# A change to a kernel

A Trainium2 kernel in raw Bass for eight cores. Each change is traced through the code before it is run; then its result is given, and at the end why.

## The inputs

From the reference program:

~~~python
kernel_name = 'mk_seq_preln_d1_jaxref_1024_f81518'
def setup_inputs(seed: int = 0):
    np.random.seed(seed)
    _w = jnp.asarray
    def _L0_attn_setup():
        import jax, jax.numpy as jnp
        import numpy as np
        EPS = 1e-08
        key = jax.random.key(seed)
        k0, k1, k2, k3 = jax.random.split(key, 4)
        B, S, D = (8, 2048, 1024)
        scale = 1.0 / np.sqrt(D)
        x = jax.random.normal(k0, (B, S, D), dtype=jnp.float32)
        Wq = jax.random.normal(k1, (D, D), dtype=jnp.float32) * scale
        Wk = jax.random.normal(k2, (D, D), dtype=jnp.float32) * scale
        Wv = jax.random.normal(k3, (D, D), dtype=jnp.float32) * scale
        return {'x': x, 'Wq': Wq, 'Wk': Wk, 'Wv': Wv}
    _L0_attn_in = _L0_attn_setup()
    def _L0_ffn_setup():
        import jax, jax.numpy as jnp
        import numpy as np
        BLOCK = 16
        _GRID = jnp.array([0.0, 0.5, 1.0, 1.5, 2.0, 3.0, 4.0, 6.0], dtype=jnp.float32)
        _MID = jnp.array([0.25, 0.75, 1.25, 1.75, 2.5, 3.5, 5.0], dtype=jnp.float32)
        def fp4_quant_dequant(x):
            shape = x.shape
            xb = x.reshape(shape[:-1] + (shape[-1] // BLOCK, BLOCK))
            scale = jnp.max(jnp.abs(xb), axis=-1, keepdims=True) / 6.0
            scale = jnp.maximum(scale, jnp.float32(1e-12))
            xn = xb / scale
            idx = jnp.searchsorted(_MID, jnp.abs(xn))
            q = _GRID[idx] * jnp.sign(xn) * scale
            return q.reshape(shape)
        def fp4_linear(x, w):
            xq = fp4_quant_dequant(x)
            wq = fp4_quant_dequant(w)
            return jnp.einsum('bsk,nk->bsn', xq, wq)
        key = jax.random.key(seed)
        k1, k2, k3, k4 = jax.random.split(key, 4)
        H, I = (1024, 2816)
        x = jax.random.normal(k1, (4, 4096, H), dtype=jnp.float32)
        w_gate = jax.random.normal(k2, (I, H), dtype=jnp.float32) * 0.02
        w_up = jax.random.normal(k3, (I, H), dtype=jnp.float32) * 0.02
        w_down = jax.random.normal(k4, (H, I), dtype=jnp.float32) * 0.02
        return {'x': x, 'w_gate': w_gate, 'w_up': w_up, 'w_down': w_down}
    _L0_ffn_in = _L0_ffn_setup()
    _d = {
        "L0_attn_x": _L0_attn_in["x"],
        "L0_attn_Wq": _L0_attn_in["Wq"],
        "L0_attn_Wk": _L0_attn_in["Wk"],
        "L0_attn_Wv": _L0_attn_in["Wv"],
        "L0_ffn_w_gate": _L0_ffn_in["w_gate"],
        "L0_ffn_w_up": _L0_ffn_in["w_up"],
        "L0_ffn_w_down": _L0_ffn_in["w_down"],
    }
    _x0 = _d["L0_attn_x"]
    _d["L0_attn_x"] = jax.random.normal(jax.random.fold_in(jax.random.key(seed), 1), (32, 2048, 1024), dtype=_x0.dtype)
    del _x0
    return _d
~~~

## The kernel

This version passes the check below. Parts that the changes do not touch are left out, as marked.

~~~python
import numpy as np
import ml_dtypes
import contextlib
import concourse.bass as bass
import concourse.mybir as mybir
from concourse.bass_utils import run_bass_kernel_spmd
dt = mybir.dt
F32, F16, I16 = dt.float32, dt.float16, dt.int16
ALU = mybir.AluOpType
ACT = mybir.ActivationFunctionType
AX = mybir.AxisListType
D = 1024
DFF = 2816
NCORES = 8
_c = np.float64(np.pi) / 512.0
PI_HI = float(np.float32(_c))
PI_LO = float(np.float32(_c - np.float64(np.float32(_c))))
SCALE_UP = 16384.0
ACT_CONSTS = [1e-8]
INV_N2 = 2.0 / 1024.0
_CONST_CACHE = {}
def host_consts():
# ... lines 23 to 31 left out
    MF = np.concatenate([mc, ms[:, 1:512]], axis=1).astype(np.int16)
    t = np.arange(128)
    U = (t[:, None] <= t[None, :]).astype(np.float16)
    _CONST_CACHE.update(MF=MF, U=U)
    return _CONST_CACHE
def build(nb, seq):
    NT = nb * (seq // 128)
    NCH = seq // 128
    rows = nb * seq
    nc = bass.Bass("TRN2", target_bir_lowering=False)
    h_x = nc.dram_tensor("x", [rows, D], F32, kind="ExternalInput").ap()
    h_wq = nc.dram_tensor("wq", [D, D], F32, kind="ExternalInput").ap()
    h_wk = nc.dram_tensor("wk", [D, D], F32, kind="ExternalInput").ap()
    h_wv = nc.dram_tensor("wv", [D, D], F32, kind="ExternalInput").ap()
    h_wg = nc.dram_tensor("wg", [DFF, D], F32, kind="ExternalInput").ap()
    h_wu = nc.dram_tensor("wu", [DFF, D], F32, kind="ExternalInput").ap()
    h_wd = nc.dram_tensor("wd", [D, DFF], F32, kind="ExternalInput").ap()
    h_mf = nc.dram_tensor("mf", [D, D], I16, kind="ExternalInput").ap()
    h_u = nc.dram_tensor("u", [128, 128], F16, kind="ExternalInput").ap()
    h_out = nc.dram_tensor("out", [rows, D], F32, kind="ExternalOutput").ap()
    h_x2 = nc.dram_tensor("x2spill", [rows, D], F32, kind="Internal").ap()
    h_wuT = nc.dram_tensor("wuT", [128, 8 * DFF], F16, kind="Internal").ap()
    h_wdT = nc.dram_tensor("wdT", [128, 22 * D], F16, kind="Internal").ap()
    es = contextlib.ExitStack()
    SB = lambda n, s, d=F32: es.enter_context(nc.sbuf_tensor(n, s, d))
    SEM = lambda n: es.enter_context(nc.semaphore(n))
# ... lines 58 to 63 left out
    NXA = 6
    NQ = 2
# ... lines 66 to 85 left out
    PSA = [es.enter_context(nc.psum_tensor(f"psa{i}", [128, D], F32)) for i in range(3)]
    PSD = es.enter_context(nc.psum_tensor("psd", [128, D], F32))
    with contextlib.ExitStack() as scope1:
        S1 = lambda n, s, d=F32: scope1.enter_context(nc.sbuf_tensor(n, s, d))
# ... lines 90 to 93 left out
    with contextlib.ExitStack() as scopeA:
        SA = lambda n, s, d=F32: scopeA.enter_context(nc.sbuf_tensor(n, s, d))
        G16 = {k: SA(f"g16_{k}", [128, 8 * D], F16) for k in "kqv"}
        A16 = SA("a16", [128, 8 * D], F16)
        x_sb = [SA(f"x_{i}", [128, D]) for i in range(NXA)]
# ... lines 99 to 105 left out
        with contextlib.ExitStack() as scopeP:
            SP_ = lambda n, s, d=F32: scopeP.enter_context(nc.sbuf_tensor(n, s, d))
# ... lines 108 to 120 left out
    WuT = SB2("wuT_sb", [128, 8 * DFF], F16)
    WdT = SB2("wdT_sb", [128, 22 * D], F16)
    NX = 5
# ... lines 124 to 134 left out
    JCH = [(o, min(512, DFF - o)) for o in range(0, DFF, 512)]
    SEC = [(0, 1024), (1024, 1024), (2048, 768)]
    NJ = len(JCH)
    jobs = [("u", i, 0, D) for i in range(22)] + [("g", i, 0, D) for i in range(22)]
    for i in range(8):
        for off in range(0, DFF, D):
            jobs.append(("d", i, off, min(D, DFF - off)))
    NW = len(jobs)
    h_wsrc = {"g": h_wg, "u": h_wu, "d": h_wd}
    NQST = [sum(1 for j in range(r, NW, 2) if jobs[j][0] != "g") for r in range(2)]
    NPRE = 8
    def jobs_of(i):
        if i < 0:
            return list(range(NPRE))
        return [NPRE + i] if NPRE + i < NW else []
    PRO = max(NT - 2, NW - NPRE + 2)
    NI = max(NT + 3, PRO + 3)
    s_const, s_u, s_ang, s_sin = map(SEM, ("const", "u", "ang", "sin"))
    s_mf = [SEM(f"mf{i}") for i in range(4)]
    s_wraw = [SEM(f"wraw{i}") for i in range(3)]
    s_w16, s_gpe, s_g, s_r16 = map(SEM, ("w16", "gpe", "g", "r16"))
    s_aT = SEM("aT")
    s_a = SEM("a")
    s_x = [SEM(f"xld{i}") for i in range(NXA)]
    s_st = [SEM(f"st{i}") for i in range(NXA)]
    s_bn, s_rs, s_xln, s_xa = map(SEM, ("bn", "rs", "xln", "xa"))
    s_xlT = [SEM(f"xlT{r}") for r in range(2)]
    s_k, s_q, s_v, s_cu, s_cr, s_inv = map(SEM, ("k", "q", "v", "cu", "cr", "inv"))
    s_ek, s_eq, s_ev, s_sq, s_ua, s_ch = map(SEM, ("ek", "eq", "ev", "sq", "ua", "ch"))
    s_un, s_z, s_w, s_x2 = map(SEM, ("un", "z", "w", "x2"))
# ... lines 165 to 169 left out
    s_wu = [SEM(f"wu{j}") for j in range(NJ)]
    s_wd = [SEM(f"wd{m}") for m in range(3)]
# ... lines 172 to 179 left out
    def b3(ap):
        return ap.rearrange("p (b k) -> p b k", k=16)
    def bc(ap, n):
        return ap.unsqueeze(2).broadcast_to((128, n, 16))
    def nst(j, r):
        return sum(1 for i in range(r, j, 2) if jobs[i][0] != "g")
    def quant_a(v, src, bm, sd, iv, dst, w, sem, base):
        nbk = w // 16
        v.tensor_reduce(bm[:, 0:nbk], b3(src), AX.X, ALU.max,
                        apply_absolute_value=True).then_inc(sem, 1)
        v.wait_ge(sem, base + 1)
        v.tensor_scalar(sd[:, 0:nbk], bm[:, 0:nbk], SCALE_UP / 6.0, SCALE_UP * 1e-12,
                        ALU.mult, ALU.max).then_inc(sem, 1)
        v.wait_ge(sem, base + 2)
        v.reciprocal(iv[:, 0:nbk], sd[:, 0:nbk]).then_inc(sem, 1)
        v.wait_ge(sem, base + 3)
        v.tensor_tensor(b3(dst), b3(src), bc(iv[:, 0:nbk], nbk), ALU.mult).then_inc(sem, 1)
    def quant_bits(v, n16, sem, base):
        bits = n16.bitcast(I16)
        v.wait_ge(sem, base + 4)
        v.tensor_scalar(bits, bits, 255.0, None, ALU.add).then_inc(sem, 1)
        v.wait_ge(sem, base + 5)
        v.tensor_scalar(bits, bits, -512, None, ALU.bitwise_and).then_inc(sem, 1)
    def quant_b(v, n16, sd, dst, w, sem, base):
        nbk = w // 16
        quant_bits(v, n16, sem, base)
        v.wait_ge(sem, base + 6)
        v.tensor_tensor(b3(dst), b3(n16), bc(sd[:, 0:nbk], nbk), ALU.mult).then_inc(sem, 1)
    def row(t):
        return t * 128
    def xrload(sp, t):
        if t >= NX:
            sp.wait_ge(s_out[t % NX], 16 * (t // NX))
        sp.wait_ge(s_st[t % NXA], 16 * (t // NXA + 1))
        sp.dma_start(xr[t % NX][:], h_x2[row(t):row(t) + 128, :]).then_inc(s_xr[t % NX], 16)
    def xqtr(sp, t):
        sp.wait_ge(s_xqz, 7 * t + 7)
        if t >= 2:
            sp.wait_ge(s_gu, NJ * (t - 1))
        sp.dma_start_transpose(xqT[t % 2][:], xq[t % 2][:]).then_inc(s_xqT[t % 2], 16)
    def wu_load(sp):
        for j, (o, w) in enumerate(JCH):
            sp.dma_start(WuT[:, 8 * o:8 * (o + w)], h_wuT[:, 8 * o:8 * (o + w)]).then_inc(s_wu[j], 16)
    def ffn_sync(sp):
        def hT(t, m):
            o, w = SEC[m]
            sp.wait_ge(s_hqz, 7 * (3 * t + m) + 7)
            if t >= 2:
                sp.wait_ge(s_dn, t - 1)
            sp.dma_start_transpose(hqT[t % 2][:, o // 128:(o + w) // 128, :],
                                   hq[(3 * t + m) % 2][:, 0:w]).then_inc(s_hqT[t % 2][m], 16)
        def wd_load():
            for m, (o, w) in enumerate(SEC):
                g0, g1 = o // 128, (o + w) // 128
                sp.dma_start(WdT[:, g0 * D:g1 * D], h_wdT[:, g0 * D:g1 * D]).then_inc(s_wd[m], 16)
        sp.wait_ge(s_inv, NT)
        for i in range(NXA):
            sp.wait_ge(s_st[i], 16 * len(range(i, NT, NXA)))
        wd_load()
        for t in range(NT):
            if t + 1 < NT:
                xqtr(sp, t + 1)
            if t + 3 < NT:
                xrload(sp, t + 3)
            hT(t, 0)
            hT(t, 1)
            hT(t, 2)
        for i in range(NX):
            n = len(range(i, NT, NX))
            if n:
                sp.wait_ge(s_out[i], 16 * n)
    def stats2(g, t):
        r = t % 2
        g.wait_ge(s_bn2, 3 * t + 3)
        if t >= 2:
            g.wait_ge(s_xf, t - 1)
        g.tensor_scalar(ve2[r][:], mv2[r][:, 1:2], 1e-5, None, ALU.add).then_inc(s_rs2, 1)
        g.wait_ge(s_rs2, 3 * t + 1)
        g.tensor_tensor(rs2[r][:], ve2[r][:], mhalf[:], ALU.pow).then_inc(s_rs2, 1)
        g.wait_ge(s_rs2, 3 * t + 2)
        g.tensor_scalar(nm2[r][:], mv2[r][:, 0:1], rs2[r][:], -1.0, ALU.mult,
                        ALU.mult).then_inc(s_rs2, 1)
    def ffn_gpsimd(g):
        def store(t):
            g.wait_ge(s_res, t + 1)
            g.dma_start(h_out[row(t):row(t) + 128, :], xr[t % NX][:]).then_inc(s_out[t % NX], 16)
        stats2(g, 1)
        for t in range(NT):
            if t >= 2:
                store(t - 2)
            if t + 2 < NT:
                stats2(g, t + 2)
        store(NT - 2)
        store(NT - 1)
    def xnorm(s, t):
        s.wait_ge(s_rs2, 3 * t + 3)
        if t >= 1:
            s.wait_ge(s_xqz, 7 * (t - 1) + 4)
        else:
            s.wait_ge(s_qz, 7 * NW)
        s.activation(xf[:], xr[t % NX][:], ACT.Identity, bias=nm2[t % 2][:],
                     scale=rs2[t % 2][:]).then_inc(s_xf, 1)
    def ffn_scalar(s):
        def silu(t, j):
            o, w = JCH[j]
            n = NJ * t + j
            s.wait_ge(s_gu, n + 1)
            if n >= 3:
                s.wait_ge(s_h, n - 2)
            s.activation(sil[n % 3][:, 0:w], PSF(n)[:, 0:w], ACT.Silu).then_inc(s_sil, 1)
        xnorm(s, 1)
        for t in range(NT):
            for j in range(NJ):
                silu(t, j)
                if j == 2 and t + 2 < NT:
                    xnorm(s, t + 2)
    def xstats(v, t):
        r = t % 2
        v.wait_ge(s_xr[t % NX], 16 * (t // NX + 1))
        if t >= 2:
            v.wait_ge(s_rs2, 3 * (t - 1))
        v.bn_stats(st2[r][:, 0:6], xr[t % NX][:, 0:512]).then_inc(s_bn2, 1)
        v.bn_stats(st2[r][:, 6:12], xr[t % NX][:, 512:1024]).then_inc(s_bn2, 1)
        v.wait_ge(s_bn2, 3 * t + 2)
        v.bn_aggr(mv2[r][:], st2[r][:]).then_inc(s_bn2, 1)
    def xquant_a(v, t):
        v.wait_ge(s_xf, t + 1)
        if t >= 1:
            v.wait_ge(s_xqz, 7 * t)
        quant_a(v, xf[:], xbm, xsd, xiv, xn[:], D, s_xqz, 7 * t)
    def xquant_b(v, t):
        if t >= 2:
            v.wait_ge(s_xqT[t % 2], 16 * (t // 2))
        elif t == 0:
            for r in range(2):
                v.wait_ge(s_qT[r], 16 * len(range(r, NW, 2)))
        quant_b(v, xn[:], xsd, xq[t % 2][:], D, s_xqz, 7 * t)
    def ffn_vector(v):
        def hmul(t, j):
            o, w = JCH[j]
            n = NJ * t + j
            m = j // 2
            v.wait_ge(s_sil, n + 1)
            if t >= 1:
                v.wait_ge(s_hqz, 7 * (3 * (t - 1) + m) + 4)
            v.tensor_tensor(hf[m][:, o - 1024 * m:o - 1024 * m + w], sil[n % 3][:, 0:w],
                            PSF(n)[:, 512:512 + w], ALU.mult).then_inc(s_h, 1)
        def hquant_a(t, m):
            o, w = SEC[m]
            n = 3 * t + m
            v.wait_ge(s_h, NJ * t + 2 * m + 2)
            if n >= 1:
                v.wait_ge(s_hqz, 7 * n)
            quant_a(v, hf[m][:, 0:w], hbm, hsd, hiv, hn[:, 0:w], w, s_hqz, 7 * n)
        def hquant_b(t, m):
            o, w = SEC[m]
            n = 3 * t + m
            if n >= 2:
                t2, m2 = divmod(n - 2, 3)
                v.wait_ge(s_hqT[t2 % 2][m2], 16 * (t2 // 2 + 1))
            quant_b(v, hn[:, 0:w], hsd, hq[n % 2][:, 0:w], w, s_hqz, 7 * n)
        def tail(t):
            v.wait_ge(s_dn, t + 1)
            v.tensor_tensor(xr[t % NX][:], xr[t % NX][:], PSD[:], ALU.add).then_inc(s_res, 1)
        xstats(v, 1)
        for t in range(NT):
            if t >= 2:
                tail(t - 2)
            if t + 1 < NT:
                xquant_a(v, t + 1)
            hmul(t, 0)
            if t + 1 < NT:
                xquant_b(v, t + 1)
            hmul(t, 1)
            if t + 2 < NT:
                xstats(v, t + 2)
            hmul(t, 2)
            hquant_a(t, 0)
            hmul(t, 3)
            hquant_b(t, 0)
            hmul(t, 4)
            hquant_a(t, 1)
            hmul(t, 5)
            hquant_b(t, 1)
            hquant_a(t, 2)
            hquant_b(t, 2)
        tail(NT - 2)
        tail(NT - 1)
    def PSF(n):
        return PSA[(n + NT + 2) % 3]
    def gu(pe, t, j):
        o, w = JCH[j]
        n = NJ * t + j
        r = t % 2
        if j == 0:
            pe.wait_ge(s_xqT[r], 16 * (t // 2 + 1))
        if t == 0:
            pe.wait_ge(s_wu[j], 16)
        if n < 3:
            pe.wait_ge(s_x2, NT - 2 + n)
        else:
            pe.wait_ge(s_h, n - 2)
        for kk in range(8):
            pe.matmul(PSF(n)[:, 0:w], xqT[r][:, kk, :],
                      WgT[:, kk * DFF + o: kk * DFF + o + w],
                      start=(kk == 0), stop=(kk == 7))
            mm = pe.matmul(PSF(n)[:, 512:512 + w], xqT[r][:, kk, :],
                           WuT[:, 8 * o + kk * w: 8 * o + (kk + 1) * w],
                           start=(kk == 0), stop=(kk == 7))
        mm.then_inc(s_gu, 1)
    def ffn_tensor(pe):
        def down(t):
            r = t % 2
            for m in range(3):
                pe.wait_ge(s_hqT[r][m], 16 * (t // 2 + 1))
                if t == 0:
                    pe.wait_ge(s_wd[m], 16)
            if t >= 1:
                pe.wait_ge(s_res, t)
            for gk in range(22):
                for hh in range(2):
                    mm = pe.matmul(PSD[:, hh * 512:(hh + 1) * 512], hqT[r][:, gk, :],
                                   WdT[:, gk * D + hh * 512: gk * D + (hh + 1) * 512],
                                   start=(gk == 0), stop=(gk == 21))
            mm.then_inc(s_dn, 1)
        for t in range(NT):
            for j in range(NJ):
                if t + j > 0 or PRO >= NT:
                    gu(pe, t, j)
            if t >= 1:
                down(t - 1)
        down(NT - 1)
    block = es.enter_context(nc.Block())
    def sync(sp):
        def xload(t):
            i = t % NXA
            if t >= NXA:
                sp.wait_ge(s_st[i], 16 * (t // NXA))
            sp.dma_start(x_sb[i][:], h_x[row(t):row(t) + 128, :]).then_inc(s_x[i], 16)
        def xlT(t):
            r = t % 2
            sp.wait_ge(s_xln, t + 1)
            if t >= 2:
                sp.wait_ge(s_v, t - 1)
            sp.dma_start_transpose(xlnT[r][:], xln[r][:]).then_inc(s_xlT[r], 16)
        def wTr(t):
            r = t % 2
            sp.wait_ge(s_w, 4 * t + 4)
            if t >= 2:
                sp.wait_ge(s_inv, t - 1)
            sp.dma_start_transpose(wT[r][:], w_s[r][:]).then_inc(s_wT[r], 16)
        def qload(j):
            m, i, off, wid = jobs[j]
            if j >= 2:
                sp.wait_ge(s_qz, 7 * (j - 2) + 4)
            sp.dma_start(qraw[j % 2][:, 0:wid],
                         h_wsrc[m][i * 128:(i + 1) * 128, off:off + wid]).then_inc(s_qld[j % 2], 16)
        def qtrans(j):
            m, i, off, wid = jobs[j]
            r = j % 2
            sp.wait_ge(s_qz, 7 * j + 7)
            if m == "g":
                dst = WgT[:].rearrange("p (k n) -> p k n", k=8)[:, :, i * 128:(i + 1) * 128]
            else:
                if nst(j, r) > 0:
                    sp.wait_ge(s_qst[r], 16 * nst(j, r))
                dst = qT[r][:, 0:wid // 128, :]
            sp.dma_start_transpose(dst, q16[r][:, 0:wid]).then_inc(s_qT[r], 16)
        def qstore(j):
            m, i, off, wid = jobs[j]
            r = j % 2
            if m == "g":
                return
            sp.wait_ge(s_qT[r], 16 * (j // 2 + 1))
            if m == "u":
                o, w = JCH[i * 128 // 512]
                c = i * 128 - o
                dst = h_wuT[:, 8 * o:8 * (o + w)].rearrange("p (k n) -> p k n", k=8)[:, :, c:c + 128]
            else:
                k0 = off // 128
                dst = h_wdT.rearrange("p (k n) -> p k n", k=22)[:, k0:k0 + wid // 128,
                                                                i * 128:(i + 1) * 128]
            sp.dma_start(dst, qT[r][:, 0:wid // 128, :]).then_inc(s_qst[r], 16)
        sp.dma_start(u16[:], h_u).then_inc(s_u, 16)
        for ki, h_w in enumerate((h_wk, h_wq, h_wv)):
# ... lines 465 to 469 left out
            if ki == 0:
# ... lines 471 to 473 left out
                for ec in range(8):
                    sp.dma_start_transpose(
                        A16[:].rearrange("p (k n) -> p k n", k=8)[:, :, ec * 128:(ec + 1) * 128],
                        F16b[:, ec * D:(ec + 1) * D]).then_inc(s_aT, 16)
        qload(0)
        qload(1)
        xlT(0)
        for j in range(NPRE):
            qtrans(j)
            qstore(j)
            qload(j + 2)
        sp.wait_ge(s_gpe, 24)
        prev = []
        for i in range(NI):
            if i + 2 < NT:
                xload(i + 2)
            if i == PRO - 1:
                for r in range(2):
                    sp.wait_ge(s_qst[r], 16 * NQST[r])
                xrload(sp, 0)
            cur = jobs_of(i)
            for j in prev:
                qtrans(j)
            if i + 1 < NT:
                xlT(i + 1)
            for j in prev:
                qstore(j)
            if i == PRO + 2:
                sp.wait_ge(s_v, NT)
                xrload(sp, 1)
                xrload(sp, 2)
                wu_load(sp)
                xqtr(sp, 0)
            if 1 <= i <= NT:
                wTr(i - 1)
            for j in cur:
                if j + 2 < NW:
                    qload(j + 2)
            prev = cur
        ffn_sync(sp)
    def gpsimd(g):
        for i, cv in enumerate(ACT_CONSTS):
            g.memset(cpool[:, i:i + 1], cv).then_inc(s_const, 1)
        g.memset(mhalf[:], -0.5).then_inc(s_const, 1)
        g.wait_ge(s_const, len(ACT_CONSTS) + 1)
        def stats_xa(t):
            i = t % NXA
            g.wait_ge(s_bn, 3 * t + 3)
            if t >= 1:
                g.wait_ge(s_xln, t)
                g.wait_ge(s_xa, t)
            g.tensor_scalar(vtmp[:], mv[:, 1:2], 1e-5, None, ALU.add).then_inc(s_rs, 1)
            g.wait_ge(s_rs, 4 * t + 1)
            g.tensor_tensor(rsn[:], vtmp[:], mhalf[:], ALU.pow).then_inc(s_rs, 1)
            g.wait_ge(s_rs, 4 * t + 2)
            g.tensor_scalar(nmn[:], mv[:, 0:1], rsn[:], -1.0, ALU.mult,
                            ALU.mult).then_inc(s_rs, 1)
            g.tensor_scalar(rp1[:], rsn[:], 1.0, None, ALU.add).then_inc(s_rs, 1)
            g.wait_ge(s_rs, 4 * t + 4)
            g.wait_ge(s_xln, t + 1)
            g.tensor_scalar(x_sb[i][:], x_sb[i][:], rp1[:], nmn[:], ALU.mult,
                            ALU.add).then_inc(s_xa, 1)
        def usum(t):
            g.wait_ge(s_sq, t + 1)
            g.tensor_tensor(uu[:, :, 1:512], uu[:, :, 1:512], uu[:, :, 513:1024],
                            ALU.add).then_inc(s_ua, 1)
        def store(t):
            g.wait_ge(s_x2, t + 1)
            g.dma_start(h_x2[row(t):row(t) + 128, :], x_sb[t % NXA][:]).then_inc(s_st[t % NXA], 16)
        def wq_scale(j):
            m, i, off, wid = jobs[j]
            nbk = wid // 16
            g.wait_ge(s_qz, 7 * j + 6)
            if j >= 2:
                g.wait_ge(s_qT[j % 2], 16 * (j // 2))
            g.tensor_tensor(b3(q16[j % 2][:, 0:wid]), b3(qn[:, 0:wid]), bc(qsd[:, 0:nbk], nbk),
                            ALU.mult).then_inc(s_qz, 1)
        for j in jobs_of(-1)[:2]:
            wq_scale(j)
        stats_xa(0)
        for j in jobs_of(-1)[2:]:
            wq_scale(j)
        for i in range(NI):
            if 3 <= i < NT + 3:
                store(i - 3)
            if i + 1 < NT:
                stats_xa(i + 1)
            if i < NT:
                usum(i)
            for j in jobs_of(i):
                wq_scale(j)
            if i == PRO:
                stats2(g, 0)
        ffn_gpsimd(g)
    def scalar(s):
        def normx(t):
            s.wait_ge(s_rs, 4 * t + 3)
            if t >= 2:
                s.wait_ge(s_xlT[t % 2], 16 * (t // 2))
            s.activation(xln[t % 2][:], x_sb[t % NXA][:], ACT.Identity, bias=nmn[:],
                         scale=rsn[:]).then_inc(s_xln, 1)
        def evac_g(n):
            s.wait_ge(s_gpe, n + 1)
            kn, dc = "kqv"[n // 8], n % 8
            s.copy(G16[kn][:, dc * D:(dc + 1) * D], PSA[n % 3][:]).then_inc(s_g, 1)
        for ec in range(4):
            s.dma_start(mfs[ec][:], h_mf[ec * 128:(ec + 1) * 128, :]).then_inc(s_mf[ec], 16)
        s.wait_ge(s_const, len(ACT_CONSTS) + 1)
        for ec in range(8):
            s.wait_ge(s_ang, 2 * ec + 2)
            s.activation(F16b[:, ec * D:(ec + 1) * D], angb[ec % 2][:], ACT.Sin).then_inc(s_sin, 1)
            if ec + 4 < 8:
                s.dma_start(mfs[ec][:], h_mf[(ec + 4) * 128:(ec + 5) * 128, :]).then_inc(s_mf[ec], 16)
        for n in range(16):
            evac_g(n)
        normx(0)
        for n in range(16, 24):
            evac_g(n)
        s.wait_ge(s_g, 24)
        for i in range(NT):
            r = i % 2
            s.wait_ge(s_k, i + 1)
            if i >= 2:
                s.wait_ge(s_un, 2 * (i - 1))
            s.copy(fkq[r][:, 0, :], PSA[(4 * i) % 3][:]).then_inc(s_ek, 1)
            if i + 1 < NT:
                normx(i + 1)
            s.wait_ge(s_q, i + 1)
            s.copy(fkq[r][:, 1, :], PSA[(4 * i + 1) % 3][:]).then_inc(s_eq, 1)
            s.wait_ge(s_ek, i + 1)
            s.wait_ge(s_eq, i + 1)
            if i >= 1:
                s.wait_ge(s_ch, 4 * i)
            s.activation(uu[:], fkq[r][:], ACT.Square).then_inc(s_sq, 1)
            s.wait_ge(s_v, i + 1)
            if i >= 2:
                s.wait_ge(s_z, 4 * (i - 1))
            s.copy(fv[r][:], PSA[(4 * i + 2) % 3][:]).then_inc(s_ev, 1)
            u = uu[:, :, 0:513]
            s.wait_ge(s_ua, i + 1)
# ... lines 614 to 618 left out
            s.wait_ge(s_ch, 4 * i + 3)
            if i >= 1:
                s.wait_ge(s_un, 2 * i)
            s.activation(nn[:, :, 0:513], u, ACT.Exp, scale=-1.0).then_inc(s_ch, 1)
            if i == PRO:
                xnorm(s, 0)
        if PRO >= NT:
            xnorm(s, 0)
        ffn_scalar(s)
    def vector(v):
        def wcast(i):
            ki, ec = i // 8, i % 8
            W16 = W16b if ki == 1 else W16a
            v.wait_ge(s_wraw[i % 3], 16 * (i // 3 + 1))
            if ki == 2:
                v.wait_ge(s_gpe, 8)
            v.tensor_copy(W16[:, ec * D:(ec + 1) * D], wraw[i % 3][:]).then_inc(s_w16, 1)
        v.wait_ge(s_u, 16)
        v.tensor_scalar(r16[:], u16[:], -1.0, 1.0, ALU.mult, ALU.add).then_inc(s_r16, 1)
        for ec in range(8):
            r = ec % 2
            v.wait_ge(s_mf[ec % 4], 16 * (ec // 4 + 1))
            if ec >= 2:
                v.wait_ge(s_sin, ec - 1)
            v.tensor_scalar(angb[r][:], mfs[ec % 4][:], PI_HI, None, ALU.mult).then_inc(s_ang, 1)
            v.wait_ge(s_ang, 2 * ec + 1)
            v.scalar_tensor_tensor(angb[r][:], mfs[ec % 4][:], PI_LO, angb[r][:], ALU.mult,
                                   ALU.add).then_inc(s_ang, 1)
            wcast(ec)
        for i in range(8, 16):
            wcast(i)
        def lnstat(t):
            i = t % NXA
            v.wait_ge(s_x[i], 16 * (t // NXA + 1))
            if t >= 1:
                v.wait_ge(s_rs, 4 * t)
            v.bn_stats(stats[:, 0:6], x_sb[i][:, 0:512]).then_inc(s_bn, 1)
            v.bn_stats(stats[:, 6:12], x_sb[i][:, 512:1024]).then_inc(s_bn, 1)
            v.wait_ge(s_bn, 3 * t + 2)
            v.bn_aggr(mv[:], stats[:]).then_inc(s_bn, 1)
        for i in range(16, 24):
            wcast(i)
        v.wait_ge(s_aT, 16 * 8)
        A3 = A16[:].rearrange("p (k n) -> p k n", k=8)
        v.tensor_scalar(A3[0:1, 0:8:4, :], A3[0:1, 0:8:4, :], 0.5, None, ALU.mult).then_inc(s_a, 1)
        def unit(t):
            r = t % 2
            v.wait_ge(s_ch, 4 * t + 4)
            if t >= 2:
                v.wait_ge(s_w, 4 * (t - 1))
            v.tensor_tensor(kq[r][:, :, 0:513], fkq[r][:, :, 0:513], nn[:, :, 0:513],
                            ALU.mult).then_inc(s_un, 1)
            v.tensor_tensor(kq[r][:, :, 513:1024], fkq[r][:, :, 513:1024], nn[:, :, 1:512],
                            ALU.mult).then_inc(s_un, 1)
        def half2(ap):
            return ap.rearrange("p (h f) -> p h f", h=2)
        def zmul(t):
            r = t % 2
            k_, f_, z_ = kq[r][:, 0, :], fv[r][:], z_s[r]
            v.wait_ge(s_ev, t + 1)
            v.wait_ge(s_un, 2 * t + 2)
            if t >= 1:
                v.wait_ge(s_z, 4 * t)
            if t >= 2:
                if (t - 2) % NCH == NCH - 1:
                    v.wait_ge(s_cu, t - 1)
                else:
                    v.wait_ge(s_cr, (t - 2) - (t - 2) // NCH + 1)
            v.tensor_tensor(z_[:], k_, f_, ALU.mult).then_inc(s_z, 1)
            v.tensor_tensor(half2(zx[:]), half2(k_), half2(f_)[:, ::-1, :], ALU.mult).then_inc(s_z, 1)
            v.wait_ge(s_z, 4 * t + 1)
            v.tensor_tensor(z_[:, 1:512], z_[:, 1:512], z_[:, 513:1024], ALU.subtract).then_inc(s_z, 1)
            v.wait_ge(s_z, 4 * t + 3)
            v.tensor_tensor(z_[:, 513:1024], zx[:, 1:512], zx[:, 513:1024], ALU.add).then_inc(s_z, 1)
        def wmul(t):
            r = t % 2
            q_, w_ = kq[r][:, 1, :], w_s[r]
            v.wait_ge(s_cu, t + 1)
            if t >= 1:
                v.wait_ge(s_w, 4 * t)
            if t >= 2:
                v.wait_ge(s_wT[r], 16 * (t // 2))
            v.tensor_tensor(w_[:], PSD[:], q_, ALU.mult).then_inc(s_w, 1)
            v.tensor_tensor(half2(wx[:]), half2(PSD[:])[:, ::-1, :], half2(q_), ALU.mult).then_inc(s_w, 1)
            v.wait_ge(s_w, 4 * t + 1)
            v.tensor_tensor(w_[:, 1:512], w_[:, 1:512], w_[:, 513:1024], ALU.add).then_inc(s_w, 1)
            v.wait_ge(s_w, 4 * t + 3)
            v.tensor_tensor(w_[:, 513:1024], wx[:, 1:512], wx[:, 513:1024],
                            ALU.subtract).then_inc(s_w, 1)
        def x2(t):
            i = t % NXA
            v.wait_ge(s_inv, t + 1)
            v.wait_ge(s_xa, t + 1)
            v.scalar_tensor_tensor(x_sb[i][:], PSA[(4 * t + 11) % 3][:], INV_N2, x_sb[i][:], ALU.mult,
                                   ALU.add).then_inc(s_x2, 1)
        def wq_a(j):
            m, i, off, wid = jobs[j]
            v.wait_ge(s_qld[j % 2], 16 * (j // 2 + 1))
            if j >= 1:
                v.wait_ge(s_qz, 7 * j)
            quant_a(v, qraw[j % 2][:, 0:wid], qbm, qsd, qinv, qn[:, 0:wid], wid, s_qz, 7 * j)
        def wq_b(j):
            m, i, off, wid = jobs[j]
            quant_bits(v, qn[:, 0:wid], s_qz, 7 * j)
        for j in jobs_of(-1)[:2]:
            wq_a(j)
            wq_b(j)
        lnstat(0)
        for j in jobs_of(-1)[2:]:
            wq_a(j)
            wq_b(j)
        for i in range(NI):
            if 3 <= i < NT + 3:
                x2(i - 3)
            if i + 1 < NT:
                lnstat(i + 1)
            if 1 <= i <= NT:
                unit(i - 1)
                zmul(i - 1)
            js = jobs_of(i)
            for j in js[:1]:
                wq_a(j)
            if 1 <= i <= NT:
                wmul(i - 1)
            for j in js[:1]:
                wq_b(j)
            if i == PRO:
                xstats(v, 0)
            if i == PRO + 1:
                xquant_a(v, 0)
                xquant_b(v, 0)
        ffn_vector(v)
    def tensor(pe):
        for ki in range(3):
            W16 = W16b if ki == 1 else W16a
            for dc in range(8):
# ... lines 755 to 768 left out
                mm.then_inc(s_gpe, 1)
        def proj(t, kn, dst, sem):
            r = t % 2
            for kk in range(8):
                for hh in range(2):
                    mm = pe.matmul(
                        dst[:, hh * 512:(hh + 1) * 512], xlnT[r][:, kk, :],
                        G16[kn][:, kk * D + hh * 512: kk * D + (hh + 1) * 512],
                        start=(kk == 0), stop=(kk == 7))
            mm.then_inc(sem, 1)
        def cum(t):
            c = t % NCH
            r = t % 2
            pe.wait_ge(s_z, 4 * t + 4)
            if c == 0 and t >= 1:
                pe.wait_ge(s_w, 4 * t - 2)
            for hh in range(2):
                mm = pe.matmul(PSD[:, hh * 512:(hh + 1) * 512], u16[:],
                               z_s[r][:, hh * 512:(hh + 1) * 512],
                               start=(c == 0), stop=True, skip_group_check=True)
            mm.then_inc(s_cu, 1)
        def carry(t):
            c = t % NCH
            r = t % 2
            if c == NCH - 1:
                return
            pe.wait_ge(s_w, 4 * t + 2)
            for hh in range(2):
                mm = pe.matmul(PSD[:, hh * 512:(hh + 1) * 512], r16[:],
                               z_s[r][:, hh * 512:(hh + 1) * 512],
                               start=False, stop=True, skip_group_check=True)
            mm.then_inc(s_cr, 1)
        def inverse(t):
            r = t % 2
            pe.wait_ge(s_wT[r], 16 * (t // 2 + 1))
            dst = PSA[(4 * t + 11) % 3]
            for kk in range(8):
                for hh in range(2):
                    mm = pe.matmul(dst[:, hh * 512:(hh + 1) * 512], wT[r][:, kk, :],
                                   A16[:, kk * D + hh * 512: kk * D + (hh + 1) * 512],
                                   start=(kk == 0), stop=(kk == 7))
            mm.then_inc(s_inv, 1)
        pe.wait_ge(s_r16, 1)
        pe.wait_ge(s_a, 1)
        pe.wait_ge(s_g, 24)
        for i in range(NT + 2):
            if i < NT:
                pe.wait_ge(s_xlT[i % 2], 16 * (i // 2 + 1))
                if i >= 1:
                    pe.wait_ge(s_eq, i)
                proj(i, "k", PSA[(4 * i) % 3], s_k)
                if i >= 1:
                    pe.wait_ge(s_ev, i)
                proj(i, "q", PSA[(4 * i + 1) % 3], s_q)
                if i >= 3:
                    pe.wait_ge(s_x2, i - 2)
                proj(i, "v", PSA[(4 * i + 2) % 3], s_v)
            if 1 <= i <= NT:
                cum(i - 1)
            if i == NT + 1 and PRO < NT:
                gu(pe, 0, 0)
            if i >= 2:
                pe.wait_ge(s_ek, min(i + 1, NT))
                if i >= NT:
                    pe.wait_ge(s_eq, NT)
                    pe.wait_ge(s_ev, NT)
                    if i >= 3:
                        pe.wait_ge(s_x2, i - 2)
                inverse(i - 2)
            if 1 <= i <= NT:
                carry(i - 1)
        ffn_tensor(pe)
    block.sync(sync)
    block.gpsimd(gpsimd)
    block.scalar(scalar)
    block.vector(vector)
    block.tensor(tensor)
    es.close()
    return nc
def kernel(L0_attn_x, L0_attn_Wq, L0_attn_Wk, L0_attn_Wv,
           L0_ffn_w_gate, L0_ffn_w_up, L0_ffn_w_down):
    x = np.ascontiguousarray(np.asarray(L0_attn_x, dtype=np.float32))
    B, S, _ = x.shape
# ... lines 852 to 874 left out
~~~

## The check

Each version is built for the chip and then run in the instruction-level simulator with its race detector on. The run must end, and the outputs must be finite and agree with the reference within bounds. A version can fail by a data race, a semaphore race, a deadlock, NaN or inf, wrong values, a read of memory that it has not written, or a refusal by the build. The simulator fills memory that was never written with NaN and refuses most reads of bytes that still belong to an earlier tile. The race detector takes semaphore waits and drains, with what follows from them, as order. Queue order serves between TensorE's matmuls and transposes, except in the row-tile case below; on another engine it does not order a compute instruction's write after an earlier compute instruction's read, whatever the distance. It also counts as data races, when nothing orders them, two engines on one PSUM bank and 32-partition quadrant, reads included; two matmuls from different row tiles of one tiling mode into one bank and quadrant; and two Pool instructions in which different Q7 cores both read or both write the same 16 partitions, the cores being counted from each operand's start partition. A wait on an engine's compute instruction covers its earlier compute instructions. Most reads of SBUF or PSUM bytes last written under another tensor's name are refused, padding included.

## Change 1, to the kernel above

~~~diff
--- before.py
+++ after.py
@@ -147,8 +147,8 @@
         if i < 0:
             return list(range(NPRE))
         return [NPRE + i] if NPRE + i < NW else []
-    PRO = max(NT - 2, NW - NPRE + 2)
-    NI = max(NT + 3, PRO + 3)
+    PRO = NT - 3
+    assert NW - NPRE <= PRO - 1
     s_const, s_u, s_ang, s_sin = map(SEM, ("const", "u", "ang", "sin"))
     s_mf = [SEM(f"mf{i}") for i in range(4)]
     s_wraw = [SEM(f"wraw{i}") for i in range(3)]
@@ -217,9 +217,13 @@
         if t >= 2:
             sp.wait_ge(s_gu, NJ * (t - 1))
         sp.dma_start_transpose(xqT[t % 2][:], xq[t % 2][:]).then_inc(s_xqT[t % 2], 16)
-    def wu_load(sp):
+    def wu_load(g):
         for j, (o, w) in enumerate(JCH):
-            sp.dma_start(WuT[:, 8 * o:8 * (o + w)], h_wuT[:, 8 * o:8 * (o + w)]).then_inc(s_wu[j], 16)
+            g.dma_start(WuT[:, 8 * o:8 * (o + w)], h_wuT[:, 8 * o:8 * (o + w)]).then_inc(s_wu[j], 16)
+    def wd_load(g):
+        for m, (o, w) in enumerate(SEC):
+            g0, g1 = o // 128, (o + w) // 128
+            g.dma_start(WdT[:, g0 * D:g1 * D], h_wdT[:, g0 * D:g1 * D]).then_inc(s_wd[m], 16)
     def ffn_sync(sp):
         def hT(t, m):
             o, w = SEC[m]
@@ -228,14 +232,6 @@
                 sp.wait_ge(s_dn, t - 1)
             sp.dma_start_transpose(hqT[t % 2][:, o // 128:(o + w) // 128, :],
                                    hq[(3 * t + m) % 2][:, 0:w]).then_inc(s_hqT[t % 2][m], 16)
-        def wd_load():
-            for m, (o, w) in enumerate(SEC):
-                g0, g1 = o // 128, (o + w) // 128
-                sp.dma_start(WdT[:, g0 * D:g1 * D], h_wdT[:, g0 * D:g1 * D]).then_inc(s_wd[m], 16)
-        sp.wait_ge(s_inv, NT)
-        for i in range(NXA):
-            sp.wait_ge(s_st[i], 16 * len(range(i, NT, NXA)))
-        wd_load()
         for t in range(NT):
             if t + 1 < NT:
                 xqtr(sp, t + 1)
@@ -264,6 +260,10 @@
             g.wait_ge(s_res, t + 1)
             g.dma_start(h_out[row(t):row(t) + 128, :], xr[t % NX][:]).then_inc(s_out[t % NX], 16)
         stats2(g, 1)
+        g.wait_ge(s_inv, NT)
+        for i in range(NXA):
+            g.wait_ge(s_st[i], 16 * len(range(i, NT, NXA)))
+        wd_load(g)
         for t in range(NT):
             if t >= 2:
                 store(t - 2)
@@ -287,11 +287,12 @@
             if n >= 3:
                 s.wait_ge(s_h, n - 2)
             s.activation(sil[n % 3][:, 0:w], PSF(n)[:, 0:w], ACT.Silu).then_inc(s_sil, 1)
-        xnorm(s, 1)
         for t in range(NT):
             for j in range(NJ):
                 silu(t, j)
-                if j == 2 and t + 2 < NT:
+                if j == 0 and t == 0:
+                    xnorm(s, 1)
+                if j == (4 if t == 0 else 2) and t + 2 < NT:
                     xnorm(s, t + 2)
     def xstats(v, t):
         r = t % 2
@@ -314,6 +315,14 @@
             for r in range(2):
                 v.wait_ge(s_qT[r], 16 * len(range(r, NW, 2)))
         quant_b(v, xn[:], xsd, xq[t % 2][:], D, s_xqz, 7 * t)
+    def inv_dst(t):
+        return PSA[(4 * t + 11) % 3] if t < NT - 1 else PSD
+    def x2(v, t):
+        i = t % NXA
+        v.wait_ge(s_inv, t + 1)
+        v.wait_ge(s_xa, t + 1)
+        v.scalar_tensor_tensor(x_sb[i][:], inv_dst(t)[:], INV_N2, x_sb[i][:], ALU.mult,
+                               ALU.add).then_inc(s_x2, 1)
     def ffn_vector(v):
         def hmul(t, j):
             o, w = JCH[j]
@@ -342,7 +351,23 @@
             v.wait_ge(s_dn, t + 1)
             v.tensor_tensor(xr[t % NX][:], xr[t % NX][:], PSD[:], ALU.add).then_inc(s_res, 1)
         xstats(v, 1)
-        for t in range(NT):
+        hmul(0, 0)
+        hmul(0, 1)
+        xquant_a(v, 1)
+        hmul(0, 2)
+        x2(v, NT - 1)
+        xquant_b(v, 1)
+        hmul(0, 3)
+        hquant_a(0, 0)
+        hmul(0, 4)
+        hquant_b(0, 0)
+        xstats(v, 2)
+        hmul(0, 5)
+        hquant_a(0, 1)
+        hquant_b(0, 1)
+        hquant_a(0, 2)
+        hquant_b(0, 2)
+        for t in range(1, NT):
             if t >= 2:
                 tail(t - 2)
             if t + 1 < NT:
@@ -375,8 +400,10 @@
             pe.wait_ge(s_xqT[r], 16 * (t // 2 + 1))
         if t == 0:
             pe.wait_ge(s_wu[j], 16)
-        if n < 3:
+        if n < 2:
             pe.wait_ge(s_x2, NT - 2 + n)
+        elif n == 2:
+            pe.wait_ge(s_ev, NT)
         else:
             pe.wait_ge(s_h, n - 2)
         for kk in range(8):
@@ -396,6 +423,8 @@
                     pe.wait_ge(s_wd[m], 16)
             if t >= 1:
                 pe.wait_ge(s_res, t)
+            else:
+                pe.wait_ge(s_x2, NT)
             for gk in range(22):
                 for hh in range(2):
                     mm = pe.matmul(PSD[:, hh * 512:(hh + 1) * 512], hqT[r][:, gk, :],
@@ -404,7 +433,7 @@
             mm.then_inc(s_dn, 1)
         for t in range(NT):
             for j in range(NJ):
-                if t + j > 0 or PRO >= NT:
+                if t > 0 or j > 2:
                     gu(pe, t, j)
             if t >= 1:
                 down(t - 1)
@@ -478,33 +507,34 @@
         qload(0)
         qload(1)
         xlT(0)
+        xlT(1)
         for j in range(NPRE):
+            qload(j + 2)
             qtrans(j)
             qstore(j)
-            qload(j + 2)
         sp.wait_ge(s_gpe, 24)
         prev = []
-        for i in range(NI):
+        for i in range(NT + 1):
             if i + 2 < NT:
                 xload(i + 2)
+            cur = jobs_of(i)
+            for j in prev:
+                qtrans(j)
+            if i == PRO + 2:
+                xqtr(sp, 0)
+            if 1 <= i and i + 1 < NT:
+                xlT(i + 1)
+            for j in prev:
+                qstore(j)
             if i == PRO - 1:
                 for r in range(2):
                     sp.wait_ge(s_qst[r], 16 * NQST[r])
                 xrload(sp, 0)
-            cur = jobs_of(i)
-            for j in prev:
-                qtrans(j)
-            if i + 1 < NT:
-                xlT(i + 1)
-            for j in prev:
-                qstore(j)
-            if i == PRO + 2:
+            if i == NT:
                 sp.wait_ge(s_v, NT)
                 xrload(sp, 1)
                 xrload(sp, 2)
-                wu_load(sp)
-                xqtr(sp, 0)
-            if 1 <= i <= NT:
+            if i >= 1:
                 wTr(i - 1)
             for j in cur:
                 if j + 2 < NW:
@@ -548,15 +578,17 @@
                 g.wait_ge(s_qT[j % 2], 16 * (j // 2))
             g.tensor_tensor(b3(q16[j % 2][:, 0:wid]), b3(qn[:, 0:wid]), bc(qsd[:, 0:nbk], nbk),
                             ALU.mult).then_inc(s_qz, 1)
-        for j in jobs_of(-1)[:2]:
+        stats_xa(0)
+        stats_xa(1)
+        for j in jobs_of(-1):
             wq_scale(j)
-        stats_xa(0)
-        for j in jobs_of(-1)[2:]:
-            wq_scale(j)
-        for i in range(NI):
-            if 3 <= i < NT + 3:
+        for i in range(NT + 3):
+            if i == NT:
+                g.wait_ge(s_v, NT)
+                wu_load(g)
+            if i >= 3:
                 store(i - 3)
-            if i + 1 < NT:
+            if 1 <= i and i + 1 < NT:
                 stats_xa(i + 1)
             if i < NT:
                 usum(i)
@@ -584,11 +616,12 @@
             s.activation(F16b[:, ec * D:(ec + 1) * D], angb[ec % 2][:], ACT.Sin).then_inc(s_sin, 1)
             if ec + 4 < 8:
                 s.dma_start(mfs[ec][:], h_mf[(ec + 4) * 128:(ec + 5) * 128, :]).then_inc(s_mf[ec], 16)
-        for n in range(16):
+        for n in range(24):
             evac_g(n)
-        normx(0)
-        for n in range(16, 24):
-            evac_g(n)
+            if n == 11:
+                normx(0)
+            if n == 15:
+                normx(1)
         s.wait_ge(s_g, 24)
         for i in range(NT):
             r = i % 2
@@ -596,7 +629,7 @@
             if i >= 2:
                 s.wait_ge(s_un, 2 * (i - 1))
             s.copy(fkq[r][:, 0, :], PSA[(4 * i) % 3][:]).then_inc(s_ek, 1)
-            if i + 1 < NT:
+            if 1 <= i and i + 1 < NT:
                 normx(i + 1)
             s.wait_ge(s_q, i + 1)
             s.copy(fkq[r][:, 1, :], PSA[(4 * i + 1) % 3][:]).then_inc(s_eq, 1)
@@ -622,8 +655,6 @@
             s.activation(nn[:, :, 0:513], u, ACT.Exp, scale=-1.0).then_inc(s_ch, 1)
             if i == PRO:
                 xnorm(s, 0)
-        if PRO >= NT:
-            xnorm(s, 0)
         ffn_scalar(s)
     def vector(v):
         def wcast(i):
@@ -657,6 +688,10 @@
             v.wait_ge(s_bn, 3 * t + 2)
             v.bn_aggr(mv[:], stats[:]).then_inc(s_bn, 1)
         for i in range(16, 24):
+            if i == 16:
+                lnstat(0)
+            if i == 22:
+                lnstat(1)
             wcast(i)
         v.wait_ge(s_aT, 16 * 8)
         A3 = A16[:].rearrange("p (k n) -> p k n", k=8)
@@ -705,12 +740,6 @@
             v.wait_ge(s_w, 4 * t + 3)
             v.tensor_tensor(w_[:, 513:1024], wx[:, 1:512], wx[:, 513:1024],
                             ALU.subtract).then_inc(s_w, 1)
-        def x2(t):
-            i = t % NXA
-            v.wait_ge(s_inv, t + 1)
-            v.wait_ge(s_xa, t + 1)
-            v.scalar_tensor_tensor(x_sb[i][:], PSA[(4 * t + 11) % 3][:], INV_N2, x_sb[i][:], ALU.mult,
-                                   ALU.add).then_inc(s_x2, 1)
         def wq_a(j):
             m, i, off, wid = jobs[j]
             v.wait_ge(s_qld[j % 2], 16 * (j // 2 + 1))
@@ -720,27 +749,25 @@
         def wq_b(j):
             m, i, off, wid = jobs[j]
             quant_bits(v, qn[:, 0:wid], s_qz, 7 * j)
-        for j in jobs_of(-1)[:2]:
+        for j in jobs_of(-1):
             wq_a(j)
             wq_b(j)
-        lnstat(0)
-        for j in jobs_of(-1)[2:]:
-            wq_a(j)
-            wq_b(j)
-        for i in range(NI):
-            if 3 <= i < NT + 3:
-                x2(i - 3)
-            if i + 1 < NT:
+        for i in range(NT + 1):
+            if i >= 3:
+                x2(v, i - 3)
+            if 1 <= i and i + 1 < NT:
                 lnstat(i + 1)
-            if 1 <= i <= NT:
+            if i >= 1:
                 unit(i - 1)
                 zmul(i - 1)
+            if i == NT:
+                x2(v, NT - 2)
             js = jobs_of(i)
-            for j in js[:1]:
+            for j in js:
                 wq_a(j)
-            if 1 <= i <= NT:
+            if i >= 1:
                 wmul(i - 1)
-            for j in js[:1]:
+            for j in js:
                 wq_b(j)
             if i == PRO:
                 xstats(v, 0)
@@ -801,7 +828,7 @@
         def inverse(t):
             r = t % 2
             pe.wait_ge(s_wT[r], 16 * (t // 2 + 1))
-            dst = PSA[(4 * t + 11) % 3]
+            dst = inv_dst(t)
             for kk in range(8):
                 for hh in range(2):
                     mm = pe.matmul(dst[:, hh * 512:(hh + 1) * 512], wT[r][:, kk, :],
@@ -811,32 +838,31 @@
         pe.wait_ge(s_r16, 1)
         pe.wait_ge(s_a, 1)
         pe.wait_ge(s_g, 24)
-        for i in range(NT + 2):
-            if i < NT:
-                pe.wait_ge(s_xlT[i % 2], 16 * (i // 2 + 1))
-                if i >= 1:
-                    pe.wait_ge(s_eq, i)
-                proj(i, "k", PSA[(4 * i) % 3], s_k)
-                if i >= 1:
-                    pe.wait_ge(s_ev, i)
-                proj(i, "q", PSA[(4 * i + 1) % 3], s_q)
-                if i >= 3:
-                    pe.wait_ge(s_x2, i - 2)
-                proj(i, "v", PSA[(4 * i + 2) % 3], s_v)
-            if 1 <= i <= NT:
+        for i in range(NT):
+            pe.wait_ge(s_xlT[i % 2], 16 * (i // 2 + 1))
+            if i >= 1:
+                pe.wait_ge(s_eq, i)
+            proj(i, "k", PSA[(4 * i) % 3], s_k)
+            if i >= 1:
+                pe.wait_ge(s_ev, i)
+            proj(i, "q", PSA[(4 * i + 1) % 3], s_q)
+            if i >= 3:
+                pe.wait_ge(s_x2, i - 2)
+            proj(i, "v", PSA[(4 * i + 2) % 3], s_v)
+            if i >= 1:
                 cum(i - 1)
-            if i == NT + 1 and PRO < NT:
-                gu(pe, 0, 0)
             if i >= 2:
-                pe.wait_ge(s_ek, min(i + 1, NT))
-                if i >= NT:
-                    pe.wait_ge(s_eq, NT)
-                    pe.wait_ge(s_ev, NT)
-                    if i >= 3:
-                        pe.wait_ge(s_x2, i - 2)
+                pe.wait_ge(s_ek, i + 1)
                 inverse(i - 2)
-            if 1 <= i <= NT:
+            if i >= 1:
                 carry(i - 1)
+        gu(pe, 0, 0)
+        pe.wait_ge(s_eq, NT)
+        inverse(NT - 2)
+        cum(NT - 1)
+        gu(pe, 0, 1)
+        gu(pe, 0, 2)
+        inverse(NT - 1)
         ffn_tensor(pe)
     block.sync(sync)
     block.gpsimd(gpsimd)
~~~

### Trace

1. Hunks in order.
 - PRO/NI: now `PRO = NT - 3` plus an assert; NI is gone.
 - `wu_load`, `wd_load`: loads of WuT and WdT move from sync to gpsimd, with the `s_inv`/`s_st` waits.
 - ffn_scalar: `xnorm(s, 1)` moves after silu(0,0); xnorm(2) moves to j == 4 for t = 0.
 - `inv_dst`, `x2`: inverse(NT-1) goes to PSD; x2 moves to the outer level.
 - ffn_vector: trip t = 0 is hand-written, with `x2(v, NT - 1)` inside.
 - gu/down: new waits for n = 2 and t = 0; ffn_tensor skips j 0..2 of t = 0.
 - sync: xlT(1) and qload earlier, xqtr(0) at PRO+2, loop is NT+1 trips.
 - gpsimd: stats_xa(0), (1) first; wu_load at i == NT; loop is NT+3 trips.
 - scalar: normx(0), (1) among the evac_g calls.
 - vector: lnstat(0), (1) among the casts; loop is NT+1 trips; x2(NT-2) inside trip NT.
 - tensor: tail after the loop is unrolled.

2. Numbers. x is 32 by 2048 rows; over eight cores that gives 8192 rows each, assuming an even batch split (the launch lines are left out), so NT = 64 and NCH = 16. NW = 22 + 22 + 8·3 = 68. PRO = 61, and the assert asks 60 <= 60, which holds. The last job, 67, is taken at i = 59 and is `prev` at i = 60 = PRO-1. The `s_qst` wait there now follows `qstore(j)`, so its own store is already issued.

3. Do the moved prologue statistics lock up? gpsimd starts stats_xa(0), which needs `s_bn` 3 from lnstat(0), before wcast(16). Its four `s_rs` increments all precede its `s_xln` wait, so lnstat(1)'s wait for `s_rs` 4 is met without normx. normx(0) needs `s_rs` 3 and comes after evac_g(11). stats_xa(1) needs `s_xln` 1 and `s_xa` 1, both reachable; normx(1) needs `s_rs` 7, which precedes the `s_xln` 2 wait in stats_xa(1). The position of xload(0) and xload(1) lies in left-out sync lines. Nothing printed blocks here.

4. Is wu_load ordered after the DRAM stores to h_wuT? gpsimd waits only `s_v` 64. Sync waited for `s_qst` at i = 60 and then issued xlT(62) at i = 61; PE waits for that transpose before proj(62), whose successors raise `s_v`. The order therefore follows through `s_xlT` and `s_v`. If WuT reuses G16's bytes, `s_v` 64 also covers the reads by the projections.

5. PSUM near the end. Tile 63 puts k, q, v in PSA[0], PSA[1], PSA[2]. inverse(61) goes to PSA[63 % 3 = 0] after `s_ek` 64. gu(0,0) uses PSF(0) = PSA[66 % 3 = 0] after `s_x2` 62, so x2(61) has read it. inverse(62) goes to PSA[1] after `s_eq` 64, and gu(0,1) takes PSA[1] after `s_x2` 63. gu(0,2) takes PSA[2] after `s_ev` 64. inverse(63) goes to PSD; its wait on `s_wT[1]` follows `s_w` 256, so wmul(63) has finished reading PSD. down(0) waits `s_x2` 64 before overwriting it. These banks are ordered.

6. Does the unrolled PE tail run up to inverse(63)? gu(0,0) needs `s_xqT[0]` 16 (sync, i = 63, after xquant_b(0) at vector trip 62) and `s_wu[0]` (gpsimd, i = 64, after `s_v` 64). inverse(62) needs wTr(62), from sync i = 63. Vector trip 64 does x2(61), unit(63), zmul(63), then x2(62) on inverse(62), then wmul(63). cum(63) needs `s_z` 256, which zmul(63) gives. wTr(63) follows `s_w` 256 and feeds inverse(63). All of these are reached, so `s_inv` reaches 64.

7. Who raises `s_x2`, and when? Vector trips 3..64 do x2(0)..x2(61), giving 62. `if i == NT: x2(v, NT - 2)` gives 63. The 64th is `x2(v, NT - 1)` in ffn_vector, after hmul(0,0), hmul(0,1), xquant_a(1) and hmul(0,2).

8. Who waits for 64? gpsimd runs `for i in range(NT + 3)` with `store(i - 3)`; at i = 65 store(62) waits `s_x2` 63, which is met. At i = 66 store(63) executes `g.wait_ge(s_x2, t + 1)` with t = 63, so 64. This wait stands in the main gpsimd loop, before `ffn_gpsimd(g)`.

9. Can x2(63) be reached while gpsimd sits there?
 - Vector: xstats(1) raises `s_bn2` to 6. hmul(0,0) waits `s_sil` 1.
 - Scalar: silu(0,0) needs `s_gu` 1, met. Next is xnorm(1): `s.wait_ge(s_rs2, 3 * t + 3)`, so `s_rs2` 6.
 - `s_rs2` is raised only in stats2, three per call. stats2(0) at `if i == PRO` gives 3. stats2(1) is the first line of ffn_gpsimd, behind store(63).
 - So xnorm(1) does not pass, silu(0,1) behind it does not issue, and `s_sil` stays at 1.
 - Vector hmul(0,1) waits `s_sil` 2 and stays; even past it, xquant_a(1) would wait `s_xf` 2, which xnorm(1) raises.
 - x2(63) is behind both, so `s_x2` stays at 63 and gpsimd stays at store(63).

 The ring is gpsimd store(63) → vector x2(63) → scalar xnorm(1) → gpsimd stats2(1).

10. Is there another way out of the ring? Before the change, x2(63) ran in the vector main loop, at i = 66 of NI = 67, ahead of xstats(1), so store(63) was free to go. No other printed call of stats2(1) or x2(63) exists, and gpsimd's queue does not pass a blocked wait. The loop body's unchanged lines after usum are wq_scale and stats2(0) only. The cycle is independent of timing.

11. Remaining places, briefly. sync would stop in ffn_sync at xqtr(1), waiting `s_xqz` 14. PE passes gu(0,3), which needs `s_h` 1, and stops at gu(0,4), which needs `s_h` 2. silu(0,0) now writes sil[0] while vector may still be in wmul(63); whether sil shares bytes with attention buffers is in left-out allocation lines, so no finding rests on it.

12. Weighing. The PSUM, DRAM and prologue orders close. The only aliasing doubt that could surface sooner lies in unseen lines and is merely possible. The ring of step 9 is certain on every schedule, because each wait needs an increment issued later behind another member. The forecast is a hang, with gpsimd stuck at store(63).

Verdict before the run: it deadlocks (chance of passing: 3 in 100).

### Result

The version deadlocked.

~~~text
DeadlockException: Deadlock detected!
simulate(): machine quiescent with 5 timeline(s) still parked — deadlock:
  Core 0: ACT waits for PL, PL waits for DVE, DVE waits for ACT.
  Core 0: ACT is stuck at I-5394 (EventSemaphore, just before kernel.py:280): rs2 (Sem175) is 3 and must be >= 6. PL I-3208 (TensorScalarPtr, kernel.py:252) would add 1, but comes 3 instructions after I-3205, where PL is stuck; 188 more instructions would add to it.
  Core 0: PL is stuck at I-3205 (EventSemaphore, just before kernel.py:572): x2 (Sem150) is 63 and must be >= 64. DVE I-9792 (TensorScalarPtr, kernel.py:324) would add 1, but comes 15 instructions after I-9777, where DVE is stuck.
  Core 0: DVE is stuck at I-9777 (EventSemaphore, just before kernel.py:334): sil (Sem187) is 1 and must be >= 2. ACT I-5398 (Activation, kernel.py:289) would add 1, but comes 4 instructions after I-5394, where ACT is stuck; 382 more instructions would add to it.
  Core 0: SP is stuck at I-1021 (EventSemaphore, just before kernel.py:219): xqz (Sem177) is 7 and must be >= 14. DVE I-9781 (TensorReduce, kernel.py:188) would add 1, but comes 4 instructions after I-9777, where DVE is stuck; 440 more instructions would add to it.
  Core 0: PE is stuck at I-20865 (EventSemaphore, just before kernel.py:410): h (Sem188) is 1 and must be >= 2. DVE I-9778 (TensorTensor, kernel.py:334) would add 1, but comes 1 instruction after I-9777, where DVE is stuck; 382 more instructions would add to it.
~~~

## Trying a fix

Step 9 found this ring. ACT's `rs2` 3 of 6 is xnorm(1) before stats2(1); PL's `x2` 63 of 64 is store(63); DVE's `sil` 1 of 2 is hmul(0,1) ahead of x2(63). The repair must issue stats2(1) before store(63), keeping silu(0,0) early and x2(63) late.

~~~diff
--- before.py
+++ after.py
@@ -260,5 +260,4 @@
             g.wait_ge(s_res, t + 1)
             g.dma_start(h_out[row(t):row(t) + 128, :], xr[t % NX][:]).then_inc(s_out[t % NX], 16)
-        stats2(g, 1)
         g.wait_ge(s_inv, NT)
         for i in range(NXA):
@@ -587,4 +586,6 @@
                 g.wait_ge(s_v, NT)
                 wu_load(g)
+            if i == NT + 2:
+                stats2(g, 1)
             if i >= 3:
                 store(i - 3)
~~~

stats2(1) needs only `s_bn2` 6 from xstats(1), which precedes hmul(0,0) and depends on no later Pool instruction. xnorm(1) then passes, hmul(0,1) and hmul(0,2) follow, and x2(63) frees store(63). The `s_rs2` counts keep their order. The remaining risk is a race that the hang hid: silu(0,0), hmul(0,0) or xrload(3) may share bytes with attention buffers whose allocation lines are left out. A pass is somewhat likelier than not. Chance of passing: 66 in 100.

The patched version passed the check.

The pass confirms that stats2(1) ahead of store(63) opens the ring; the patched version was not run on a chip. It cures the fault and gives up no part of the change: the increments that the moved wait for `s_bn2` 6 needs are issued ahead of x2(63) on Vector anyway. "must issue stats2(1) before store(63)" is too strong: x2(63) before xquant_a(1), with xnorm(1) after silu(0,1), would also open it. The forecast's shared bytes were a guess at left-out lines; no race appeared.

## Why change 1 failed

The deciding rule comes from code and message: a wait cannot be met by an increment queued behind it in a closed ring. The Trainium skill's page on debugging hangs lists unsatisfiable semaphore waits as a hang cause, and its PSUM page gives these three engines strict FIFO queues. Before the change, x2(63) ran in the vector main loop, ahead of the work that needs stats2(1), and that protected the store. A chip would hang too (not run).

The trace in hindsight. Step 9 decided it, with the counts that steps 7 and 8 supply, and step 11 foresaw the SP and PE stops. The message confirms NT = 64, which step 2 drew from an assumed even batch split with the launch lines left out. Step 3's doubt about the unseen loads of x is settled, since the run got past the prologue. Step 11's doubt about sil sharing bytes rested on left-out allocation lines; the patched version keeps that Silu order, which settles it for the checker alone.

To carry over. When an increment is moved later on one engine, as x2(63) was here, find each wait for it on other engines and check that nothing queued behind such a wait feeds, directly or through another engine, the instructions now ahead of the increment.
